# A change to a kernel

A Trainium2 kernel in raw Bass. Each change is traced through the code before it is run; then its result is given, and at the end why.

## The inputs

From the reference program:

~~~python
kernel_name = 'mk_adaln_ffn_d2_seqx_r4_3d198b'
~~~

The reference program's inputs, by name, type and shape:

~~~text
x: float32 [32, 64, 1024]
cond_128: float32 [32, 128]
fside_S_0: float32 [64]
L0_cond_W0: float32 [128, 128]
L0_cond_b0: float32 [128]
L0_cond_W1: float32 [128, 128]
L0_cond_b1: float32 [128]
L0_cond_W2: float32 [128, 8]
L0_cond_b2: float32 [8]
L0_cond_weight: float32 [8, 64, 64, 1]
L0_cond_bias_k: float32 [8, 64]
L0_ffn_weight: float32 [1024, 1024]
L0_ffn_bias: float32 [1024]
L0_ffn_gate_w: float32 [8, 1024]
L0_ffn_in_channel_scale: float32 [8, 1024]
L0_ffn_out_channel_scale: float32 [8, 1024]
L1_cond_weight: float32 [64, 16, 9]
L1_cond_c_weight: float32 [64, 128]
L1_ffn_W: float32 [1024, 1024]
L1_ffn_b: float32 [1024]
L1_ffn_Wq: float32 [256, 1024]
L1_ffn_Wk: float32 [256, 1024]
L1_ffn_A: float32 [8, 16, 1024]
L1_ffn_Bm: float32 [8, 1024, 16]
~~~

## The kernel

This version passes the check below. Parts that the changes do not touch are left out, as marked.

~~~python
from contextlib import ExitStack
import concourse.bass as bass
from concourse import mybir
F32 = mybir.dt.float32
F32R = mybir.dt.float32r
ALU = mybir.AluOpType
ACT = mybir.ActivationFunctionType
AX = mybir.AxisListType
P = 128
B, S, H = 32, 64, 1024
TILES = B * S // P
PAIRS = TILES // 2
L8 = H // P
HALF = 512
E = 8
K8 = 8
R = 16
DK = 32
GROUPS, CG, TAPS = 4, 16, 9
NBG = 2 * GROUPS
NB = P + 1
NQK = 2 * E * DK
NA = E * R
NH = (NQK + NA) // 2
NW = 2 * NH + HALF
EP = 32
C_W0, C_CT, C_B0, C_B1 = 0, 128, 160, 161
C_W1, C_W2, C_CW = 162, 290, 298
C_GATE, C_ID, C_SEL = 362, 618, 746
C_RLO, C_SLO, C_SSG = 754, 755, 756
C_END = 757
PRODUCTS = ((0, 0), (0, 1), (1, 0))
TURN_AT, BLOCK_AT, SUM_AT, CONV0_AT = 7, 18, 26, 8
SIGNS_FIRST = 4
LORA_AT = 11
R_B2, R_FS, R_BK = 0, 8, 72
R_HALF, R_TILE, R_END = 136, 264, 392
def adaln_ffn_kernel(nc, x, consts, rows, mix, wsign, scales, bias0, toep, wearly, wlate, bm, bias1, out):
    x1_dram = nc.dram_tensor("x1_scratch", (TILES * P, H), F32, kind="Internal").ap()
    rows_dram = nc.dram_tensor("token_rows_scratch", (2, B, S), F32, kind="Internal").ap()
    aggb_row = rows_dram[0:1].rearrange("a b s -> a (b s)")
    ctx_row = rows_dram[1:2].rearrange("a b s -> a (b s)")
    ctx = ExitStack()
    with ctx:
        def sb(name, shape, dt=F32):
            return ctx.enter_context(nc.sbuf_tensor(name, shape, dt))
        def sem(name):
            return ctx.enter_context(nc.semaphore(name))
        def sems(name):
            return [sem(f"{name}{p}") for p in range(2)]
        cst = sb("cst", [P, C_END])
        rws = sb("rws", [64, R_END])
        late = sb("late", [P, 2 * L8 * HALF], F32R)
        early = sb("early", [P, 2, L8, NW], F32R)
        lora = sb("lora", [P, 2, H], F32R)
        band = sb("band", [P, 2 * GROUPS, P])
        late_raw = sb("late_raw", [P, 2, H])
        stage = sb("stage", [P, 2, NW])
        scale_w = sb("scale_w", [P, HALF], F32R)
        parts = sb("parts", [P, 2, 2, L8, P], F32R)
        y_t = sb("y_t", [P, 2, L8, P])
        work = sb("work", [P, 3, H])
        xs = sb("xs", [P, 2, H])
        raw = sb("raw", [P, 2, NBG, NB])
        mix_w = sb("mix_w", [P, S, K8])
        weighted = sb("weighted", [P, S, K8])
        agg = sb("agg", [P, 2, S])
        att_bc = sb("att_bc", [P, TILES, K8])
        bias_bc = sb("bias_bc", [P, H])
        row_bc = sb("row_bc", [P, 2, P])
        routing = sb("routing", [P, P])
        routing_hi = sb("routing_hi", [P, P], F32R)
# ... lines 73 to 78 left out
        hid = sb("hid", [P, 2, B])
        att = sb("att", [B, 64])
        att_t = sb("att_t", [K8, B])
        tok_rows = sb("tok_rows", [B, 2, S])
        signs = late[:, :].rearrange("p (c n) -> p c n", c=L8)
        wlate_s = late[:, :].rearrange("p (a c n) -> p a c n", a=2, c=L8)
        z_t = y_t[:, 0, :, :]
        os_sb = work[:, 0, :]
        resid = work[:, 1:3, :]
        sign_src = [stage[:, 0, 0:H], stage[:, 1, 0:H], late_raw[:, 0, :], late_raw[:, 1, :], os_sb,
                    band[:, :, :].rearrange("p a n -> p (a n)"), resid[:, 0, :], resid[:, 1, :]]
        att_tiles = wh[0:B, :].rearrange("b (t k) -> b t k", t=TILES)
        att_rep = qk[0:K8, :, :].rearrange("k a n -> k (a n)").rearrange("k (b r) -> k b r", b=4)
        late_src = [late_raw[:, 0, :], late_raw[:, 1, :], stage[:, 1, 0:H], xs[:, 0, :]]
        ident = cst[:, C_ID:C_ID + P]
        bank = [ctx.enter_context(nc.psum_tensor(f"bank{k}", [P, HALF], F32)) for k in range(8)]
        consts_loaded = [sem(f"consts_loaded{k}") for k in range(3)]
        rows_loaded = sem("rows_loaded")
        mix_loaded = sem("mix_loaded")
        scales_loaded = sem("scales_loaded")
# ... lines 99 to 110 left out
        ctx_done = sem("ctx_done")
        att_step = sem("att_step")
        att_exp = sem("att_exp")
        att_turned = sem("att_turned")
        att_t_ready = sem("att_t_ready")
        aggb_done = sem("aggb_done")
        tok_rows_ready = sem("tok_rows_ready")
        att_rep_ready = sem("att_rep_ready")
        att_tiled = sem("att_tiled")
        att_spread = sem("att_spread")
        att_bc_ready = sem("att_bc_ready")
        first_rows_done = sem("first_rows_done")
        first_rows_ready = sem("first_rows_ready")
        sign_loaded = [sem(f"sign_loaded{c}") for c in range(L8)]
        signs_ready = sem("signs_ready")
        agg_weighted = sem("agg_weighted")
        agg_ready = sem("agg_ready")
# ... lines 128 to 181 left out
        def tile_rows(dram, t):
            return dram[bass.ds(t * P, P), :]
        @block.sync
        def _(sp):
            def load_x(i, p):
                sp.dma_start(xs[:, p, :], tile_rows(x, 2 * i + p)).then_inc(x_loaded[p], 16)
            def load_row(row, i, p, loaded):
                src = row[0:1, bass.ds((2 * i + p) * P, P)]
                sp.dma_start(row_bc[:, p, :], src.broadcast_to([P, P])).then_inc(loaded[p], 16)
            def load_stage(p, src, n):
                sp.dma_start(stage[:, p, 0:n], src).then_inc(stage_loaded[p], 16)
            def load_consts(k, lo, hi):
                sp.dma_start(cst[:, lo:hi], consts[:, lo:hi]).then_inc(consts_loaded[k], 16)
            def load_sign(c):
                sp.dma_start(sign_src[c], wsign[:, c, :]).then_inc(sign_loaded[c], 16)
            load_consts(0, C_W0, C_W1)
            sp.dma_start(rws[:, :], rows).then_inc(rows_loaded, 16)
            load_consts(2, C_GATE, C_END)
            load_x(0, 0)
            for c in range(3):
                load_sign(c)
            sp.dma_start(bias_bc[:, 0:HALF], scales).then_inc(scales_loaded, 16)
            load_sign(3)
            load_x(0, 1)
            for c in range(4, L8):
                load_sign(c)
            sp.wait_ge(tok_rows_ready, 2)
            sp.dma_start(rows_dram.rearrange("a b s -> b a s"), tok_rows[:, :, :]).then_inc(rows_stored, 16)
            def load_next(i, p, biased):
                sp.wait_ge(y_biased, biased)
                load_x(i, p)
                load_row(aggb_row, i, p, aggb_loaded)
            def load_again(i, p):
                sp.dma_start(resid[:, p, :], tile_rows(x, 2 * i + p)).then_inc(x_again_loaded[p], 16)
            sp.wait_ge(rows_stored, 16)
            load_next(1, 0, 2)
            for p in range(2):
                sp.wait_ge(signs_ready, 7 + p)
                load_again(0, p)
            sp.wait_ge(scale_ready, 1)
            sp.dma_start(bias_bc[:, :], bias0.broadcast_to([P, H])).then_inc(bias0_loaded, 16)
            load_next(1, 1, 4)
            late_pairs = wlate.rearrange("q (k c) n -> k q (c n)", c=2)
# ... lines 225 to 230 left out
            def store_x1(i, p):
                sp.wait_ge(x1_ready, 4 * i + 2 * p + 2)
                sp.dma_start(tile_rows(x1_dram, 2 * i + p), resid[:, p, :]).then_inc(x1_stored[p], 16)
            def replace_x1(i, p):
                store_x1(i, p)
                sp.wait_ge(x1_stored[p], 16 * (i + 1))
                load_again(i + 1, p)
            def next_chunk(i):
                sp.wait_ge(stage_hi[0], i + 1)
                sp.wait_ge(stage_lo[0], i + 1)
                load_stage(0, wearly[:, bass.ds(i + 1, 1), :].rearrange("p a n -> p (a n)"), NW)
# ... lines 242 to 254 left out
            sp.dma_start(stage[:, 1, 0:H], late_pairs[2]).then_inc(late_loaded[2], 16)
            sp.wait_ge(y_done, 2 * TILES - 2)
            sp.dma_start(xs[:, 0, :], late_pairs[3]).then_inc(late_loaded[3], 16)
            for p in range(2):
# ... lines 259 to 262 left out
            def load_raw(i, p):
                sp.wait_ge(x1_stored[p], 16 * (i + 1))
                src = tile_rows(x1_dram, 2 * i + p).rearrange("(n c) (l q) -> l c n q", c=CG, l=L8)
                half = L8 // 2
                for lo in range(2):
                    for l in range(half):
                        part = (lo * half + l) * CG
                        at = 1 - lo
                        sp.dma_start(raw[part:part + CG, p, :, at:at + P],
                                     src[(1 - lo) * half + l]).then_inc(raw_loaded[p], 16)
# ... lines 273 to 275 left out
            replace_x1(last - 1, 1)
            sp.wait_ge(xb_ready, 2 * TILES)
            sp.dma_start(bias_bc[:, :], bias1.broadcast_to([P, H])).then_inc(bias1_loaded, 16)
            store_x1(last, 0)
            store_x1(last, 1)
            def load_resid(i, p):
                sp.dma_start(resid[:, p, :], tile_rows(x1_dram, 2 * i + p)).then_inc(resid_loaded[p], 16)
# ... lines 283 to 285 left out
            def store_out(i, p, both):
                sp.wait_ge(out_ready, both)
                sp.dma_start(tile_rows(out, 2 * i + p), resid[:, p, :]).then_inc(out_stored[p], 16)
# ... lines 289 to 298 left out
            for h in range(2):
                sp.wait_ge(out_ready, 4 * last + 3 + h)
                cols = slice(h * HALF, (h + 1) * HALF)
                sp.dma_start(tile_rows(out, TILES - 1)[:, cols], resid[:, 1, cols]).then_inc(out_stored[1], 16)
            for p in range(2):
                sp.wait_ge(out_stored[p], 16 * (PAIRS + p))
        @block.tensor
        def _(pe):
            mm = nc.tensor.matmul
            pe.wait_ge(consts_loaded[0], 16)
            mm(bank[0][:, 0:B], cst[:, C_W0:C_W0 + P], cst[:, C_CT:C_CT + B], start=True, stop=True).then_inc(mlp_done, 1)
            pe.wait_ge(consts_loaded[1], 16)
            pe.wait_ge(mlp_act, 1)
            mm(bank[0][:, B:2 * B], cst[:, C_W1:C_W1 + P], hid[:, 0, :], start=True, stop=True).then_inc(mlp_done, 1)
            pe.wait_ge(mlp_act, 2)
            mm(bank[2][0:B, 0:K8], hid[:, 1, :], cst[:, C_W2:C_W2 + K8], start=True, stop=True).then_inc(mlp_done, 1)
            mm(bank[7][0:B, 0:S], cst[:, C_CT:C_CT + B], cst[:, C_CW:C_CW + S], start=True, stop=True).then_inc(ctx_done, 1)
            pe.wait_ge(consts_loaded[2], 16)
            pe.wait_ge(att_tiled, 1)
            mm(bank[2][:, 0:P], rws[0:B, R_HALF:R_HALF + P], wh[0:B, :], start=True, stop=True).then_inc(att_spread, 1)
            nc.tensor.transpose(bank[3][0:K8, 0:B], att[:, 32:32 + K8], ident[0:B, 0:B]).then_inc(att_turned, 1)
            bias_k = rws[0:K8, R_BK:R_BK + S]
            pe.wait_ge(att_t_ready, 1)
            mm(bank[5][0:B, 0:S], att_t[:, :], bias_k, start=True, stop=True).then_inc(aggb_done, 1)
            pe.wait_ge(att_rep_ready, 1)
            for b in range(4):
                last = mm(bank[4][:, b * S:(b + 1) * S], att_rep[:, b, :], bias_k, start=True, stop=True)
            last.then_inc(first_rows_done, 1)
            def inputs_of_y(i, p):
                pe.wait_ge(x_loaded[p], 16 * (i + 1))
                pe.wait_ge(agg_ready, 2 * i + p + 1)
            def product_y(i, p):
                for c in range(L8):
                    for b in range(2):
                        for g in range(2):
                            at = c * P + g * S
                            rows = slice(b * S, (b + 1) * S)
                            made = mm(bank[b][g * S:(g + 1) * S, c * S:(c + 1) * S], xs[rows, p, at:at + S],
                                      agg[rows, p, :], start=True, stop=True)
                        if c == L8 - 1:
                            made.then_inc(y_done, 1)
            def product_logits(i, p, first_tile=False):
                pe.wait_ge(y_biased, 4 * i + 2 * p + 2)
                if not first_tile:
                    pe.wait_ge(gate_exp, 2 * i + p)
                for c in range(L8):
                    at = slice(EP * (c % 4), EP * (c % 4) + EP)
                    made = mm(bank[2][at, 0:P], cst[:, C_GATE + c * EP:C_GATE + (c + 1) * EP], y_t[:, p, c, :],
                              start=(c < 4), stop=(c >= 4))
                made.then_inc(logits_made, 1)
            def sum_logits(i, p, first_tile=False):
                pe.wait_ge(logits_copied, 2 * i + p + 1)
                if not first_tile:
                    pe.wait_ge(u_ready, 4 * i + 2 * p - 1)
                mm(bank[2][:, 0:E], logits_t[:, :], cst[:, C_SEL:C_SEL + E], start=True, stop=True).then_inc(logits_done, 1)
            def turn_routing(i, p, first_tile=False):
                pe.wait_ge(routing_ready, 2 * i + p + 1)
                if not first_tile:
                    pe.wait_ge(u_ready, 4 * i + 2 * p)
                nc.tensor.transpose(bank[3][:, 0:P], routing[:, :], ident).then_inc(routing_turned, 1)
            def product_scales(i, p, first_tile=False, copied=1):
                pe.wait_ge(routing_split, 2 * i + p + 1)
                pe.wait_ge(logits_copied, 2 * i + p + copied)
                if not first_tile:
                    pe.wait_ge(out_scale_ready, 4 * i + 2 * p)
                for c in range(4):
                    for h in range(2):
                        rows = slice(32 * h, 32 * h + 32)
                        made = mm(bank[2 + h][:, c * P:(c + 1) * P], scale_w[rows, c * P:(c + 1) * P],
                                  routing_t[rows, :], start=True, stop=True)
                        if c == 3:
                            made.then_inc(in_scale_done, 1)
                    if c < 2:
                        rows = slice(64 + 32 * c, 96 + 32 * c)
                        mm(bank[6 + c][:, :], routing_t[rows, :], scale_w[rows, :], start=True,
                           stop=True).then_inc(out_scale_done, 1)
            def ffn0_step(i, p, k, first_tile=False):
                h, c, a = k // 16, k % 16 // 8 * 4 + k % 4, k % 8 // 4
                if k in (0, 8):
                    pe.wait_ge(u_hi, 4 * i + 2 * p + 1 + k // 8)
                if k in (4, 12):
                    pe.wait_ge(u_lo, 4 * i + 2 * p + 1 + k // 8)
                if k % 16 == 0 and not first_tile:
                    pe.wait_ge(scaled, 4 * i + 2 * p - 1 + h)
                if first_tile and h == 0 and a == 0:
                    pe.wait_ge(signs_ready, c + 1)
                last = mm(bank[4 + h][:, :], parts[:, p, a, c, :], signs[:, c, h * HALF:(h + 1) * HALF],
                          start=(k % 16 == 0), stop=(k % 16 == 15))
                if k % 16 == 15:
                    last.then_inc(ffn0_done, 1)
            inputs_of_y(0, 0)
            product_y(0, 0)
            inputs_of_y(0, 1)
            product_logits(0, 0, True)
            product_y(0, 1)
            sum_logits(0, 0, True)
            turn_routing(0, 0, True)
            pe.wait_ge(scale_ready, 1)
            product_scales(0, 0, True)
            def period0(i, p, one, two=None, three=None):
                for k in range(32):
                    if k == TURN_AT:
                        turn_routing(*one)
                    if k == BLOCK_AT:
                        if three:
                            inputs_of_y(*three)
                        if two:
                            product_logits(*two)
                        if three:
                            product_y(*three)
                        product_scales(*one, copied=2 if two else 1)
                    if k == SUM_AT and two:
                        sum_logits(*two)
                    ffn0_step(i, p, k)
            for k in range(32):
                if k == 6:
                    pe.wait_ge(u_ready, 1)
                    product_logits(0, 1)
                if k == 10:
                    inputs_of_y(1, 0)
                    sum_logits(0, 1)
                    product_y(1, 0)
                if k == 16:
                    turn_routing(0, 1)
                if k == 22:
                    inputs_of_y(1, 1)
                    product_logits(1, 0)
                    product_y(1, 1)
                    product_scales(0, 1, copied=2)
                if k == 28:
                    sum_logits(1, 0)
                ffn0_step(0, 0, k, True)
            period0(0, 1, (1, 0), (1, 1), (2, 0))
            with pe.Fori(1, PAIRS - 2) as i:
# ... lines 433 to 438 left out
            def inputs_of_conv(i, p):
                pe.wait_ge(raw_loaded[p], (i + 1) * (16 * L8))
            def product_conv(p, other):
                low, high = slice(0, S), slice(S, P)
                steps = ((low, 1, slice(0, P)), (high, 0, slice(0, P)), (low, 0, low), (high, 1, high))
                for n in range(NBG):
                    for k, (rows, s, cols) in enumerate(steps):
                        into = (bank[n // 4], bank[other + n // 4])[k % 2]
                        at = (n % 4) * P
                        for g in range(2):
                            last = mm(into[g * S:(g + 1) * S, at + cols.start:at + cols.stop],
                                      raw[rows, p, n, s + g * S:s + (g + 1) * S],
                                      band[rows, s * GROUPS + n % 4, cols], start=(k < 2), stop=(k >= 2))
                        if n % 4 == 3 and k >= 2:
                            last.then_inc(conv_done, 1)
            for k in range(32):
                if k == CONV0_AT:
                    pe.wait_ge(y_biased, 2 * TILES)
                    pe.wait_ge(band_loaded, 16)
                    pe.wait_ge(pads_zeroed, 2)
                    pe.wait_ge(u_ready, 2 * TILES)
                    inputs_of_conv(0, 0)
                    product_conv(0, 2)
                ffn0_step(last_i, 1, k)
            def z_step(dst, w, p, k, close=True):
                c, (a, b) = k // 3, PRODUCTS[k % 3]
                return mm(dst, parts[:, p, a, c, :], w(b, c), start=(k == 0), stop=(close and k == 23))
            def period1(i, p, ni, q, late_ready=None):
                pe.wait_ge(z_hi, 4 * i + 2 * p + 2)
                pe.wait_ge(z_lo, 4 * i + 2 * p + 2)
                for h in range(2):
                    for k in range(24):
                        if h == 1 and k == 12 and ni is not None:
                            inputs_of_conv(ni, q)
                            if late_ready:
                                pe.wait_ge(out_scale_ready, 2 * TILES)
                            else:
                                pe.wait_ge(out_ready, 4 * i + 2 * p)
# ... lines 477 to 480 left out
                if late_ready:
                    pe.wait_ge(scaled, 2 * TILES)
                o = [bank[4 + 2 * p], bank[5 + 2 * p]]
                for k in range(24):
# ... lines 485 to 490 left out
                def add_lora(h):
                    for k, (a, b) in enumerate(PRODUCTS):
                        last = mm(o[h][:, :], wh_t[:, a, :], lora[:, b, h * HALF:(h + 1) * HALF],
                                  start=False, stop=(k == 2))
                    last.then_inc(ffn1_done, 1)
# ... lines 496 to 506 left out
            pe.wait_ge(z_biased, 2)
            pe.wait_ge(u_ready, 2 * TILES)
            period1(0, 0, 0, 1, True)
            def gates(i, p):
                pe.wait_ge(qk_mult, 2 * i + p)
                pe.wait_ge(z_biased, 4 * i + 2 * p + 2)
            gates(0, 1)
            period1(0, 1, 1, 0)
            with pe.Fori(1, PAIRS - 1) as i:
                for p in range(2):
                    gates(i, p)
                    pe.wait_ge(out_ready, 4 * i + 2 * p - 2)
                    period1(i, p, i + p, 1 - p)
            gates(last_i, 0)
            pe.wait_ge(out_ready, 4 * last_i - 2)
            period1(last_i, 0, last_i, 1)
            gates(last_i, 1)
            pe.wait_ge(out_ready, 4 * last_i)
            period1(last_i, 1, None, None)
        @block.scalar
        def _(act):
            do = nc.scalar.activation
            act.dma_start(cst[:, C_W1:C_GATE], consts[:, C_W1:C_GATE]).then_inc(consts_loaded[1], 16)
            act.dma_start(mix_w[:, :, :], mix).then_inc(mix_loaded, 16)
            for k in range(2):
                act.wait_ge(mlp_done, k + 1)
                do(hid[:, k, :], bank[0][:, k * B:(k + 1) * B], ACT.Gelu,
                   bias=cst[:, C_B0 + k:C_B0 + k + 1]).then_inc(mlp_act, 1)
            act.wait_ge(att_step, 2)
            do(att[:, 16:16 + K8], att[:, 0:K8], ACT.Exp, bias=att[:, 8:9], accum_out=att[:, 9:10]).then_inc(att_exp, 1)
            act.wait_ge(att_turned, 1)
            do(att_t[:, :], bank[3][0:K8, 0:B], ACT.Copy).then_inc(att_t_ready, 1)
            do(att_rep[:, :, :], bank[3][0:K8, 0:4].rearrange("k (b a) -> k b a", a=1).broadcast_to([K8, 4, P]),
               ACT.Copy).then_inc(att_rep_ready, 1)
            act.wait_ge(first_rows_done, 1)
            do(row_bc[:, :, :].rearrange("p a n -> p (a n)"), bank[4][:, 0:2 * P], ACT.Copy).then_inc(first_rows_ready, 1)
            def take_signs(c):
                act.wait_ge(sign_loaded[c], 16)
                do(signs[:, c, :], sign_src[c], ACT.Sign).then_inc(signs_ready, 1)
            for c in range(SIGNS_FIRST - 1):
                take_signs(c)
            act.wait_ge(scales_loaded, 16)
            do(scale_w[:, :], bias_bc[:, 0:HALF], ACT.Copy, scale=cst[:, C_SSG:C_SSG + 1]).then_inc(scale_hi, 1)
            take_signs(SIGNS_FIRST - 1)
            def copy_logits(i, p):
                act.wait_ge(logits_made, 2 * i + p + 1)
                do(logits_t[:, :], bank[2][:, 0:P], ACT.Copy).then_inc(logits_copied, 1)
            def gate_exps(i, p):
                act.wait_ge(gate_max, 2 * i + p + 1)
                do(gate[:, 8:16], bank[2][:, 0:E], ACT.Exp, bias=gate[:, 0:1], accum_out=gate[:, 1:2]).then_inc(gate_exp, 1)
            def spread_routing(i, p):
                act.wait_ge(gate_rcp, 2 * i + p + 1)
                do(routing[:, :].rearrange("p (a e) -> p a e", e=E),
                   gate[:, 8:16].rearrange("p (a e) -> p a e", a=1).broadcast_to([P, P // E, E]), ACT.Copy,
                   scale=gate[:, 4:5]).then_inc(routing_ready, 1)
            def round_routing(i, p):
                act.wait_ge(routing_turned, 2 * i + p + 1)
                do(routing_hi[:, :], bank[3][:, 0:P], ACT.Copy).then_inc(routing_rounded, 1)
            def round_parts(i, p, src, ready, done, cols, halves=(0, 1)):
                for h in halves:
                    act.wait_ge(ready, 4 * i + 2 * p + h + 1)
                    do(cols(parts[:, p, 0], h), cols(src, h), ACT.Copy).then_inc(done, 1)
            by_block = lambda a, h: a[:, 4 * h:4 * h + 4, :]
            by_token = lambda a, h: a[:, :, 64 * h:64 * h + 64]
            def copy_out_scale(i, p, h, reused=True):
                act.wait_ge(out_scale_done, 4 * i + 2 * p + h + 1)
                if reused:
                    act.wait_ge(x1_ready, 4 * i + 2 * p - 1 + h)
                do(os_sb[:, h * HALF:(h + 1) * HALF], bank[6 + h][:, :], ACT.Copy).then_inc(out_scale_ready, 1)
            def round_stage(p, n, loaded, dst):
                act.wait_ge(stage_loaded[p], loaded)
                do(dst, stage[:, p, 0:n], ACT.Copy).then_inc(stage_hi[p], 1)
            def round_u(i, p, fresh=False):
                if not fresh:
                    act.wait_ge(ffn0_done, 4 * i + 2 * p - 2)
                round_parts(i, p, y_t[:, p], u_ready, u_hi, by_block)
            copy_logits(0, 0)
            take_signs(SIGNS_FIRST)
            gate_exps(0, 0)
            spread_routing(0, 0)
            take_signs(SIGNS_FIRST + 1)
            round_routing(0, 0)
            take_signs(SIGNS_FIRST + 2)
            act.wait_ge(signs_ready, SIGNS_FIRST + 3)
            round_u(0, 0, True)
            take_signs(SIGNS_FIRST + 3)
            copy_out_scale(0, 0, 0, False)
            copy_out_scale(0, 0, 1, False)
            copy_logits(0, 1)
            gate_exps(0, 1)
            spread_routing(0, 1)
            act.wait_ge(signs_ready, L8)
            round_routing(0, 1)
            copy_logits(1, 0)
            round_u(0, 1, True)
            gate_exps(1, 0)
            spread_routing(1, 0)
            copy_out_scale(0, 1, 0)
            round_stage(1, H, 16, lora[:, 0, :])
            def period0(i, p, one, two=None, chunk=None):
                if one:
# ... lines 608 to 620 left out
            period0(0, 1, (1, 0), (1, 1), 0)
            with act.Fori(1, PAIRS - 1) as i:
                period0(i, 0, (i, 1), (i + 1, 0))
                period0(i, 1, (i + 1, 0), (i + 1, 1), i)
            last = PAIRS - 1
            period0(last, 0, (last, 1))
            period0(last, 1, None, None, last)
            act.wait_ge(ffn0_done, 2 * TILES - 2)
            round_parts(0, 0, z_t, z_biased, z_hi, by_token)
            act.wait_ge(ffn0_done, 2 * TILES)
            for k in range(4):
                act.wait_ge(late_loaded[k], 16)
                do(wlate_s[:, 0, 2 * k:2 * k + 2, :].rearrange("p c n -> p (c n)"), late_src[k],
                   ACT.Copy).then_inc(late_hi, 1)
            def period1(i, p, ni, q):
                nq, n0 = NQK // 2, NH - NQK // 2
                act.wait_ge(qk_done, 4 * i + 2 * p + 1)
                do(qk[:, 0, 0:n0], bank[2][:, nq:NH], ACT.Copy).then_inc(k_copied, 1)
                act.wait_ge(qk_done, 4 * i + 2 * p + 2)
                do(qk[:, 0, n0:nq], bank[3][:, 0:nq - n0], ACT.Copy).then_inc(k_copied, 1)
                act.wait_ge(score_max, 4 * i + 2 * p + 2)
                do(gate[:, 16:24], gate[:, 24:32], ACT.Exp, bias=gate[:, 2:3], scale=float(DK) ** -0.5,
                   accum_out=gate[:, 3:4]).then_inc(score_exp, 1)
                if ni is not None:
                    round_parts(ni, q, z_t, z_biased, z_hi, by_token, (0,))
                act.wait_ge(wh_turned, 2 * i + p + 1)
                do(wh_t[:, 0, :], bank[3][:, NH:NH + P], ACT.Copy).then_inc(wh_hi, 1)
                if ni is not None:
                    round_parts(ni, q, z_t, z_biased, z_hi, by_token, (1,))
            with act.Fori(0, PAIRS - 1) as i:
                period1(i, 0, i, 1)
                period1(i, 1, i + 1, 0)
            last = PAIRS - 1
            period1(last, 0, last, 1)
            period1(last, 1, None, None)
        @block.vector
        def _(dve):
            v = nc.vector
            v.memset(raw[0:64, :, :, 0:1], 0.0).then_inc(pads_zeroed, 1)
            v.memset(raw[64:128, :, :, P:NB], 0.0).then_inc(pads_zeroed, 1)
            dve.wait_ge(rows_loaded, 16)
            dve.wait_ge(mlp_done, 3)
            v.tensor_tensor(att[:, 0:K8], bank[2][0:B, 0:K8], rws[0:B, R_B2:R_B2 + K8], ALU.add).then_inc(att_step, 1)
            dve.wait_ge(att_step, 1)
            v.tensor_reduce(att[:, 8:9], att[:, 0:K8], AX.X, ALU.max, negate=True).then_inc(att_step, 1)
            dve.wait_ge(att_exp, 1)
            v.reciprocal(att[:, 10:11], att[:, 9:10]).then_inc(att_step, 1)
            dve.wait_ge(att_step, 3)
            v.tensor_scalar(att[:, 32:32 + K8], att[:, 16:16 + K8], att[:, 10:11], None, ALU.mult).then_inc(att_step, 1)
            dve.wait_ge(att_step, 4)
            v.tensor_tensor(att_tiles, att[:, 32:32 + K8].rearrange("b (t k) -> b t k", t=1).broadcast_to([B, TILES, K8]),
                            rws[0:B, R_TILE:R_TILE + P].rearrange("b (t k) -> b t k", t=TILES), ALU.mult).then_inc(att_tiled, 1)
            dve.wait_ge(att_spread, 1)
            v.tensor_copy(att_bc[:, :, :].rearrange("p t k -> p (t k)"), bank[2][:, 0:P]).then_inc(att_bc_ready, 1)
            def mix_kernels(i, p, first_tile=False):
                t = 2 * i + p
                if not first_tile:
                    dve.wait_ge(agg_ready, t)
                v.tensor_tensor(weighted[:, :, :], mix_w[:, :, :], att_bc[:, bass.ds(t, 1), :].broadcast_to([P, S, K8]),
                                ALU.mult).then_inc(agg_weighted, 1)
                dve.wait_ge(agg_weighted, t + 1)
                v.tensor_reduce(agg[:, p, :], weighted[:, :, :], AX.X, ALU.add).then_inc(agg_ready, 1)
            dve.wait_ge(mix_loaded, 16)
            dve.wait_ge(att_bc_ready, 1)
            mix_kernels(0, 0, True)
            dve.wait_ge(ctx_done, 1)
            v.tensor_tensor(tok_rows[:, 1, :], bank[7][0:B, 0:S], rws[0:B, R_FS:R_FS + S], ALU.add).then_inc(tok_rows_ready, 1)
            dve.wait_ge(aggb_done, 1)
            v.tensor_copy(tok_rows[:, 0, :], bank[5][0:B, 0:S]).then_inc(tok_rows_ready, 1)
            def add_mix_bias(i, p, first_tiles=False):
                if first_tiles:
                    dve.wait_ge(first_rows_ready, 1)
                else:
                    dve.wait_ge(aggb_loaded[p], 16 * i)
                    dve.wait_ge(u_lo, 4 * i + 2 * p - 2)
                for b in range(2):
                    dve.wait_ge(y_done, 4 * i + 2 * p + b + 1)
                    tokens = slice(b * S, (b + 1) * S)
                    v.tensor_tensor(y_t[:, p, :, tokens], bank[b][:, :].rearrange("p (c t) -> p c t", c=L8),
                                    row_bc[:, p:p + 1, tokens].broadcast_to([P, L8, S]), ALU.add).then_inc(y_biased, 1)
            def route_max(i, p):
                dve.wait_ge(logits_done, 2 * i + p + 1)
                v.tensor_reduce(gate[:, 0:1], bank[2][:, 0:E], AX.X, ALU.max, negate=True).then_inc(gate_max, 1)
            def route_sum(i, p):
                dve.wait_ge(gate_exp, 2 * i + p + 1)
                v.reciprocal(gate[:, 4:5], gate[:, 1:2]).then_inc(gate_rcp, 1)
            def split_routing(i, p):
                dve.wait_ge(routing_rounded, 2 * i + p + 1)
                v.scalar_tensor_tensor(routing_t[:, :], routing_hi[:, :].bitcast(F32), cst[:, C_RLO:C_RLO + 1],
                                       bank[3][:, 0:P], ALU.mult, ALU.add).then_inc(routing_split, 1)
            def scale_in(i, p):
                for h in range(2):
                    dve.wait_ge(in_scale_done, 4 * i + 2 * p + h + 1)
                    y_h = y_t[:, p, 4 * h:4 * h + 4, :]
                    v.tensor_tensor(y_h, bank[2 + h][:, :].rearrange("p (c t) -> p c t", c=4), y_h,
                                    ALU.mult).then_inc(u_ready, 1)
            def take_rest(i, p, src, rounded, done, cols, halves=(0, 1)):
                for h in halves:
                    dve.wait_ge(rounded, 4 * i + 2 * p + h + 1)
                    v.tensor_tensor(cols(parts[:, p, 1], h), cols(src, h), cols(parts[:, p, 0], h).bitcast(F32),
                                    ALU.subtract).then_inc(done, 1)
            def scale_out(i, p, h):
                dve.wait_ge(ffn0_done, 4 * i + 2 * p + h + 1)
                dve.wait_ge(out_scale_ready, 4 * i + 2 * p + h + 1)
                o = os_sb[:, h * HALF:(h + 1) * HALF]
                v.tensor_tensor(o, bank[4 + h][:, :], o, ALU.mult).then_inc(scaled, 1)
            by_block = lambda a, h: a[:, 4 * h:4 * h + 4, :]
            by_token = lambda a, h: a[:, :, 64 * h:64 * h + 64]
            def rest_of_u(i, p, h):
                take_rest(i, p, y_t[:, p], u_hi, u_lo, by_block, (h,))
            add_mix_bias(0, 0, True)
            dve.wait_ge(scale_hi, 1)
            v.scalar_tensor_tensor(scale_w[:, :], bias_bc[:, 0:HALF], cst[:, C_SLO:C_SLO + 1], scale_w[:, :].bitcast(F32),
                                   ALU.mult, ALU.add).then_inc(scale_ready, 1)
            mix_kernels(0, 1)
            route_max(0, 0)
            route_sum(0, 0)
            split_routing(0, 0)
            scale_in(0, 0)
            rest_of_u(0, 0, 0)
            add_mix_bias(0, 1, True)
            rest_of_u(0, 0, 1)
            mix_kernels(1, 0)
            route_max(0, 1)
            route_sum(0, 1)
            mix_kernels(1, 1)
            add_mix_bias(1, 0)
            split_routing(0, 1)
            scale_out(0, 0, 0)
            scale_in(0, 1)
# ... lines 751 to 754 left out
            add_mix_bias(1, 1)
            mix_kernels(2, 0)
            def period0(i, p, before, one, two=None, three=None, four=None):
                scale_out(*before, 1)
                split_routing(*one)
                if four:
                    mix_kernels(*four)
                scale_out(i, p, 0)
                scale_in(*one)
# ... lines 764 to 780 left out
            def add_context(i, p, other, halves=(0, 1)):
                dve.wait_ge(ctx_loaded[p], 16 * (i + 1))
                dve.wait_ge(z_lo, 4 * i + 2 * p)
                by_group = lambda made: made[:, :].rearrange("p (n l c) -> p n l c", n=4, l=L8)
                for h in halves:
                    zt = z_t[:, :, 64 * h:64 * h + 64].rearrange("p l (n c) -> p n l c", c=CG)
                    add = row_bc[:, p:p + 1, 64 * h:64 * h + 64].rearrange("p l (n c) -> p n l c", c=CG)
                    dve.wait_ge(conv_done, 8 * i + 4 * p + 2 * h + 1)
                    v.tensor_tensor(zt, by_group(bank[h]), add.broadcast_to([P, 4, L8, CG]),
                                    ALU.add).then_inc(conv_halved, 1)
                    dve.wait_ge(conv_done, 8 * i + 4 * p + 2 * h + 2)
                    dve.wait_ge(conv_halved, 4 * i + 2 * p + h + 1)
                    v.tensor_tensor(zt, by_group(bank[other + h]), zt, ALU.add).then_inc(z_biased, 1)
            dve.wait_ge(u_lo, 2 * TILES)
            add_context(0, 0, 2)
            take_rest(0, 0, z_t, z_hi, z_lo, by_token)
            scale_out(last, 1, 0)
            scale_out(last, 1, 1)
            def rest_of_late(k):
                dve.wait_ge(late_hi, k + 1)
                cols = slice(2 * k, 2 * k + 2)
                hi, lo = (wlate_s[:, a, cols, :].rearrange("p c n -> p (c n)") for a in range(2))
                v.tensor_tensor(lo, late_src[k], hi.bitcast(F32), ALU.subtract).then_inc(late_lo, 1)
            rest_of_late(1)
            rest_of_late(3)
            def period1(i, p, ni, q):
                t1 = 2 * i + p + 1
                dve.wait_ge(k_copied, 2 * t1)
                v.tensor_tensor(qk[:, 1, :], bank[2][:, 0:NQK // 2], qk[:, 0, :], ALU.mult).then_inc(qk_mult, 1)
                dve.wait_ge(qk_mult, t1)
                v.tensor_reduce(gate[:, 24:32], qk[:, 1, :].rearrange("p (e d) -> p e d", e=E), AX.X,
                                ALU.add).then_inc(scores_ready, 1)
                dve.wait_ge(scores_ready, t1)
                v.tensor_reduce(gate[:, 5:6], gate[:, 24:32], AX.X, ALU.max, negate=True).then_inc(score_max, 1)
                dve.wait_ge(score_max, 2 * t1 - 1)
                v.tensor_scalar(gate[:, 2:3], gate[:, 5:6], float(DK) ** -0.5, None, ALU.mult).then_inc(score_max, 1)
                dve.wait_ge(score_exp, t1)
                v.reciprocal(gate[:, 6:7], gate[:, 3:4]).then_inc(score_rcp, 1)
                dve.wait_ge(score_rcp, t1)
                w = gate[:, 16:24].rearrange("p (e a) -> p e a", a=1).broadcast_to([P, E, R])
                v.scalar_tensor_tensor(wh[:, :].rearrange("p (e r) -> p e r", e=E), w, gate[:, 6:7],
                                       bank[3][:, NH - NA:NH].rearrange("p (e r) -> p e r", e=E),
                                       ALU.mult, ALU.mult).then_inc(wh_ready, 1)
                if ni is not None:
                    add_context(ni, q, 4 + 2 * q, (0,))
# ... lines 826 to 843 left out
        def _(pool):
            g = nc.gpsimd
            def add_bias0(i, p):
                pool.wait_ge(x_again_loaded[p], 16 * (i + 1))
                g.tensor_tensor(resid[:, p, :], resid[:, p, :], bias_bc[:, :], ALU.add).then_inc(xb_ready, 2)
            def make_x1(i, p, h):
                pool.wait_ge(xb_ready, 4 * i + 2 * p + 2)
                pool.wait_ge(scaled, 4 * i + 2 * p + h + 1)
                cols = slice(h * HALF, (h + 1) * HALF)
                g.tensor_tensor(resid[:, p, cols], os_sb[:, cols], resid[:, p, cols], ALU.add).then_inc(x1_ready, 1)
            def rest_of_stage(p, n, rounded, dst, hi):
                pool.wait_ge(stage_hi[p], rounded)
                g.tensor_tensor(dst, stage[:, p, 0:n], hi.bitcast(F32), ALU.subtract).then_inc(stage_lo[p], 1)
            def period0(before, now, chunk=None):
                make_x1(*before, 1)
                add_bias0(*now)
                if chunk is not None:
                    hi, lo = (early[:, a, bass.ds(chunk, 1), :].rearrange("p a n -> p (a n)") for a in range(2))
                    rest_of_stage(0, NW, chunk + 1, lo, hi)
                make_x1(*now, 0)
            pool.wait_ge(u_lo, 2)
            pool.wait_ge(bias0_loaded, 16)
            add_bias0(0, 0)
            make_x1(0, 0, 0)
            period0((0, 0), (0, 1), 0)
            rest_of_stage(1, H, 1, lora[:, 1, :], lora[:, 0, :])
            with pool.Fori(1, PAIRS) as i:
                period0((i - 1, 1), (i, 0))
                period0((i, 0), (i, 1), i)
            last = PAIRS - 1
            make_x1(last, 1, 1)
            for k in (0, 2):
                pool.wait_ge(late_hi, k + 1)
                hi, lo = (wlate_s[:, a, 2 * k:2 * k + 2, :].rearrange("p c n -> p (c n)") for a in range(2))
                g.tensor_tensor(lo, late_src[k], hi.bitcast(F32), ALU.subtract).then_inc(late_lo, 1)
            pool.wait_ge(bias1_loaded, 16)
            def add_bias1(i, p):
                pool.wait_ge(resid_loaded[p], 16 * (i + 1))
                g.tensor_tensor(resid[:, p, :], resid[:, p, :], bias_bc[:, :], ALU.add).then_inc(resid_ready, 1)
            with pool.Fori(0, PAIRS - 1) as i:
                for p in range(2):
                    add_bias1(i, p)
            add_bias1(last, 0)
            add_bias1(last, 1)
_INS = ["x", "consts", "rows", "mix", "wsign", "scales", "bias0", "toep", "wearly", "wlate", "bm", "bias1"]
def lay_out(a):
# ... lines 890 to 895 left out
    consts = z(P, C_END)
# ... lines 897 to 906 left out
    rows = z(64, R_END)
# ... lines 908 to 916 left out
    mix = np.tile(f["L0_cond_weight"].reshape(K8, S, S).transpose(2, 1, 0), (2, 1, 1))
    scales = np.concatenate([np.tile(perm(f[name], 1)[:, h * HALF:(h + 1) * HALF], (4, 1))
# ... lines 919 to 934 left out
def kernel(**inputs):
# ... lines 936 to 941 left out
    for name in _INS:
        a = np.ascontiguousarray(given[name])
        arrays[f"in_{name}"] = a
        args.append(nc.dram_tensor(f"in_{name}", a.shape, mybir.dt.from_np(a.dtype), kind="ExternalInput").ap())
    out = nc.dram_tensor("out_tokens", (TILES * P, H), F32, kind="ExternalOutput").ap()
# ... lines 947 to 951 left out
~~~

## The check

Each version is built for the chip and then run in the instruction-level simulator with its race detector on. The run must end, and the outputs must be finite and agree with the reference within bounds. A version can fail by a data race, a semaphore race, a deadlock, NaN or inf, wrong values, a read of memory that it has not written, or a refusal by the build. The simulator fills memory that was never written with NaN and refuses most reads of bytes that still belong to an earlier tile. The race detector takes semaphore waits and drains, with what follows from them, as order. Queue order serves between TensorE's matmuls and transposes, except in the row-tile case below; on another engine it does not order a compute instruction's write after an earlier compute instruction's read, whatever the distance. It also counts as data races, when nothing orders them, two engines on one PSUM bank and 32-partition quadrant, reads included; two matmuls from different row tiles of one tiling mode into one bank and quadrant; and two Pool instructions in which different Q7 cores both read or both write the same 16 partitions, the cores being counted from each operand's start partition. A wait on an engine's compute instruction covers its earlier compute instructions. Most reads of SBUF or PSUM bytes last written under another tensor's name are refused, padding included.

## Change 1, to the kernel above

~~~diff
--- before.py
+++ after.py
@@ -31,7 +31,6 @@
 C_END = 757
 PRODUCTS = ((0, 0), (0, 1), (1, 0))
 TURN_AT, BLOCK_AT, SUM_AT, CONV0_AT = 7, 18, 26, 8
-SIGNS_FIRST = 4
 LORA_AT = 11
 R_B2, R_FS, R_BK = 0, 8, 72
 R_HALF, R_TILE, R_END = 136, 264, 392
@@ -195,13 +194,14 @@
             def load_sign(c):
                 sp.dma_start(sign_src[c], wsign[:, c, :]).then_inc(sign_loaded[c], 16)
             load_consts(0, C_W0, C_W1)
-            sp.dma_start(rws[:, :], rows).then_inc(rows_loaded, 16)
+            load_consts(1, C_W1, C_GATE)
             load_consts(2, C_GATE, C_END)
             load_x(0, 0)
-            for c in range(3):
+            for c in range(2):
                 load_sign(c)
             sp.dma_start(bias_bc[:, 0:HALF], scales).then_inc(scales_loaded, 16)
-            load_sign(3)
+            for c in range(2, 4):
+                load_sign(c)
             load_x(0, 1)
             for c in range(4, L8):
                 load_sign(c)
@@ -316,14 +316,17 @@
             pe.wait_ge(consts_loaded[2], 16)
             pe.wait_ge(att_tiled, 1)
             mm(bank[2][:, 0:P], rws[0:B, R_HALF:R_HALF + P], wh[0:B, :], start=True, stop=True).then_inc(att_spread, 1)
+            pe.wait_ge(att_step, 4)
             nc.tensor.transpose(bank[3][0:K8, 0:B], att[:, 32:32 + K8], ident[0:B, 0:B]).then_inc(att_turned, 1)
             bias_k = rws[0:K8, R_BK:R_BK + S]
+            def first_rows(p):
+                pe.wait_ge(att_rep_ready, p + 1)
+                for b in range(2 * p, 2 * p + 2):
+                    last = mm(bank[4][:, b * S:(b + 1) * S], att_rep[:, b, :], bias_k, start=True, stop=True)
+                last.then_inc(first_rows_done, 1)
+            first_rows(0)
             pe.wait_ge(att_t_ready, 1)
             mm(bank[5][0:B, 0:S], att_t[:, :], bias_k, start=True, stop=True).then_inc(aggb_done, 1)
-            pe.wait_ge(att_rep_ready, 1)
-            for b in range(4):
-                last = mm(bank[4][:, b * S:(b + 1) * S], att_rep[:, b, :], bias_k, start=True, stop=True)
-            last.then_inc(first_rows_done, 1)
             def inputs_of_y(i, p):
                 pe.wait_ge(x_loaded[p], 16 * (i + 1))
                 pe.wait_ge(agg_ready, 2 * i + p + 1)
@@ -388,10 +391,11 @@
                     last.then_inc(ffn0_done, 1)
             inputs_of_y(0, 0)
             product_y(0, 0)
+            first_rows(1)
+            product_logits(0, 0, True)
+            sum_logits(0, 0, True)
             inputs_of_y(0, 1)
-            product_logits(0, 0, True)
             product_y(0, 1)
-            sum_logits(0, 0, True)
             turn_routing(0, 0, True)
             pe.wait_ge(scale_ready, 1)
             product_scales(0, 0, True)
@@ -526,7 +530,7 @@
         @block.scalar
         def _(act):
             do = nc.scalar.activation
-            act.dma_start(cst[:, C_W1:C_GATE], consts[:, C_W1:C_GATE]).then_inc(consts_loaded[1], 16)
+            act.dma_start(rws[:, :], rows).then_inc(rows_loaded, 16)
             act.dma_start(mix_w[:, :, :], mix).then_inc(mix_loaded, 16)
             for k in range(2):
                 act.wait_ge(mlp_done, k + 1)
@@ -535,19 +539,25 @@
             act.wait_ge(att_step, 2)
             do(att[:, 16:16 + K8], att[:, 0:K8], ACT.Exp, bias=att[:, 8:9], accum_out=att[:, 9:10]).then_inc(att_exp, 1)
             act.wait_ge(att_turned, 1)
+            def repeat_first(p):
+                pair = bank[3][0:K8, 2 * p:2 * p + 2].rearrange("k (b a) -> k b a", a=1)
+                do(att_rep[:, 2 * p:2 * p + 2, :], pair.broadcast_to([K8, 2, P]), ACT.Copy).then_inc(att_rep_ready, 1)
+            def copy_first(p):
+                act.wait_ge(first_rows_done, p + 1)
+                do(row_bc[:, p, :], bank[4][:, p * P:(p + 1) * P], ACT.Copy).then_inc(first_rows_ready, 1)
+            repeat_first(0)
             do(att_t[:, :], bank[3][0:K8, 0:B], ACT.Copy).then_inc(att_t_ready, 1)
-            do(att_rep[:, :, :], bank[3][0:K8, 0:4].rearrange("k (b a) -> k b a", a=1).broadcast_to([K8, 4, P]),
-               ACT.Copy).then_inc(att_rep_ready, 1)
-            act.wait_ge(first_rows_done, 1)
-            do(row_bc[:, :, :].rearrange("p a n -> p (a n)"), bank[4][:, 0:2 * P], ACT.Copy).then_inc(first_rows_ready, 1)
+            repeat_first(1)
+            copy_first(0)
             def take_signs(c):
                 act.wait_ge(sign_loaded[c], 16)
                 do(signs[:, c, :], sign_src[c], ACT.Sign).then_inc(signs_ready, 1)
-            for c in range(SIGNS_FIRST - 1):
+            for c in range(2):
                 take_signs(c)
             act.wait_ge(scales_loaded, 16)
             do(scale_w[:, :], bias_bc[:, 0:HALF], ACT.Copy, scale=cst[:, C_SSG:C_SSG + 1]).then_inc(scale_hi, 1)
-            take_signs(SIGNS_FIRST - 1)
+            copy_first(1)
+            take_signs(2)
             def copy_logits(i, p):
                 act.wait_ge(logits_made, 2 * i + p + 1)
                 do(logits_t[:, :], bank[2][:, 0:P], ACT.Copy).then_inc(logits_copied, 1)
@@ -581,15 +591,15 @@
                     act.wait_ge(ffn0_done, 4 * i + 2 * p - 2)
                 round_parts(i, p, y_t[:, p], u_ready, u_hi, by_block)
             copy_logits(0, 0)
-            take_signs(SIGNS_FIRST)
             gate_exps(0, 0)
             spread_routing(0, 0)
-            take_signs(SIGNS_FIRST + 1)
             round_routing(0, 0)
-            take_signs(SIGNS_FIRST + 2)
-            act.wait_ge(signs_ready, SIGNS_FIRST + 3)
+            take_signs(3)
+            take_signs(4)
+            act.wait_ge(signs_ready, 5)
             round_u(0, 0, True)
-            take_signs(SIGNS_FIRST + 3)
+            for c in range(5, L8):
+                take_signs(c)
             copy_out_scale(0, 0, 0, False)
             copy_out_scale(0, 0, 1, False)
             copy_logits(0, 1)
@@ -666,10 +676,10 @@
             dve.wait_ge(att_exp, 1)
             v.reciprocal(att[:, 10:11], att[:, 9:10]).then_inc(att_step, 1)
             dve.wait_ge(att_step, 3)
+            v.scalar_tensor_tensor(att_tiles, att[:, 16:16 + K8].rearrange("b (t k) -> b t k", t=1).broadcast_to([B, TILES, K8]),
+                                   att[:, 10:11], rws[0:B, R_TILE:R_TILE + P].rearrange("b (t k) -> b t k", t=TILES),
+                                   ALU.mult, ALU.mult).then_inc(att_tiled, 1)
             v.tensor_scalar(att[:, 32:32 + K8], att[:, 16:16 + K8], att[:, 10:11], None, ALU.mult).then_inc(att_step, 1)
-            dve.wait_ge(att_step, 4)
-            v.tensor_tensor(att_tiles, att[:, 32:32 + K8].rearrange("b (t k) -> b t k", t=1).broadcast_to([B, TILES, K8]),
-                            rws[0:B, R_TILE:R_TILE + P].rearrange("b (t k) -> b t k", t=TILES), ALU.mult).then_inc(att_tiled, 1)
             dve.wait_ge(att_spread, 1)
             v.tensor_copy(att_bc[:, :, :].rearrange("p t k -> p (t k)"), bank[2][:, 0:P]).then_inc(att_bc_ready, 1)
             def mix_kernels(i, p, first_tile=False):
@@ -685,11 +695,12 @@
             mix_kernels(0, 0, True)
             dve.wait_ge(ctx_done, 1)
             v.tensor_tensor(tok_rows[:, 1, :], bank[7][0:B, 0:S], rws[0:B, R_FS:R_FS + S], ALU.add).then_inc(tok_rows_ready, 1)
+            mix_kernels(0, 1)
             dve.wait_ge(aggb_done, 1)
             v.tensor_copy(tok_rows[:, 0, :], bank[5][0:B, 0:S]).then_inc(tok_rows_ready, 1)
             def add_mix_bias(i, p, first_tiles=False):
                 if first_tiles:
-                    dve.wait_ge(first_rows_ready, 1)
+                    dve.wait_ge(first_rows_ready, p + 1)
                 else:
                     dve.wait_ge(aggb_loaded[p], 16 * i)
                     dve.wait_ge(u_lo, 4 * i + 2 * p - 2)
@@ -732,7 +743,6 @@
             dve.wait_ge(scale_hi, 1)
             v.scalar_tensor_tensor(scale_w[:, :], bias_bc[:, 0:HALF], cst[:, C_SLO:C_SLO + 1], scale_w[:, :].bitcast(F32),
                                    ALU.mult, ALU.add).then_inc(scale_ready, 1)
-            mix_kernels(0, 1)
             route_max(0, 0)
             route_sum(0, 0)
             split_routing(0, 0)
~~~

### Trace

1. The hunks, in order.
- `SIGNS_FIRST` is removed.
- SP now loads consts chunk 1 in place of `rws`. Signs 0 and 1 precede `scales`; signs 2 and 3 follow it.
- PE gains `pe.wait_ge(att_step, 4)` before the `att` transpose. The four first-row matmuls into bank 4 become `first_rows(p)`, two each, with `att_rep_ready` and `first_rows_done` now counting to 2. `first_rows(0)` precedes the bank 5 matmul.
- PE runs `first_rows(1)` after `product_y(0, 0)`, and `sum_logits(0, 0)` before `product_y(0, 1)`.
- ACT loads `rws`. It splits the `att_rep` copy and the bank 4 to `row_bc` copy in two, and reorders the sign copies.
- DVE computes `att_tiles` with `scalar_tensor_tensor` from `att[:, 16:24]`, moves `mix_kernels(0, 1)` earlier, and waits `first_rows_ready` at `p + 1`.

2. Loads. Do all readers of `rws` and `cst` still wait? `rows_loaded` still gets 16 from one DMA, and DVE waits 16 before its first read. PE reads `rws` only after `att_tiled`, which DVE raises after that wait. Chunk 1 raises `consts_loaded[1]` by 16, and PE waits it before using `C_W1`. The Gelu biases sit at 160 and 161, in chunk 0 (0:162), which `mlp_done` covers. ACT's `C_SSG` is in chunk 2; ACT has passed `att_turned`, which follows PE's wait on `consts_loaded[2]`. All are covered.

3. `att_tiles`. The new instruction reads `att[:, 16:24]` (behind `att_exp`), `att[:, 10:11]` (behind `att_step` 3) and `rws`. All start at partition 0 in SBUF and are fp32; the scalar is [32, 1], and the shapes are [32, 16, 8]. It writes `wh[0:B]`, which PE reads after `att_tiled`. `att[:, 32:40]` is now written after `att_tiled`, so does the transpose read it too early? The added `pe.wait_ge(att_step, 4)` covers that write: the four increments come from DVE, each at its own count.

4. Bank 3 at the head. The transpose raises `att_turned`, and ACT then reads bank 3 three times: `repeat_first(0)`, `att_t`, `repeat_first(1)`. PE's next bank 3 write is `turn_routing(0, 0)`, behind `routing_ready` 1, a later ACT instruction. A wait on it covers the earlier three reads.

5. Bank 5. DVE reads it in the `tok_rows[:, 0, :]` copy. PE's next write there is `ffn0_step` with k = 16 of the first tile, far behind DVE's later `u_ready` increments as seen through `u_hi`. Ordered.

6. Bank 4, first half. PE's `first_rows(0)` waits `att_rep_ready` 1, writes `bank[4][:, 0:128]`, and raises `first_rows_done` to 1. ACT's `copy_first(0)` waits 1 and runs `do(row_bc[:, p, :], bank[4][:, p * P:(p + 1) * P], ACT.Copy)`, reading columns 0:128 on all 128 partitions and raising `first_rows_ready` to 1.

7. Bank 4, second half. PE's `first_rows(1)` waits `pe.wait_ge(att_rep_ready, 2)` and writes `bank[4][:, 128:256]` on all 128 partitions. Both halves lie in one 2 KiB bank, in all four quadrants. Does anything make `first_rows(1)` wait for `copy_first(0)` to finish reading?

8. PE's waits between the two calls, traced to their sources:
- `att_t_ready` 1: ACT's `att_t` copy, issued before `copy_first(0)`.
- `x_loaded[0]` 16: an SP DMA that waits on nothing of ACT's.
- `agg_ready` 1: DVE's `mix_kernels(0, 0)`. Before it DVE waits `rows_loaded`, `mlp_done`, `att_step`, `att_exp`, `att_spread`, `mix_loaded`, `att_bc_ready` and `agg_weighted`. ACT's latest contribution is `att_exp`, before the transpose.
- `att_rep_ready` 2: raised by `repeat_first(1)`, which stands one instruction ahead of `copy_first(0)` on ACT.

None of these comes from `copy_first(0)` or anything after it.

9. Could `first_rows_ready` reach PE another way? Its only waiter shown is DVE's `add_mix_bias`, which runs after `mix_kernels(0, 1)`. The result reaches PE through `y_biased` 2 in `product_logits(0, 0, True)`, placed after `first_rows(1)`. That is one call too late.

10. The access pair is therefore a PE write to bank 4 and an ACT read of bank 4, in the same quadrants, with no order between them. Disjoint columns do not help: the Trainium skill's PSUM page states that two engines on one bank and quadrant collide even where they touch disjoint columns. The old code made all four matmuls before the one ACT read, so it had no such pair. Every line on this path is printed.

11. Bank 4, later. `copy_first(1)` waits `first_rows_done` 2, after both matmul groups. PE's next bank 4 write is in `ffn0_step(0, 0, 0, True)`, behind `u_hi` from later ACT work. This pair is ordered.

12. Logits order. `product_logits(0, 0)` waits `y_biased` 2, so `product_y(0, 1)` may rewrite banks 0 and 1. `sum_logits(0, 0)` waits `logits_copied` 1 before writing bank 2, so ACT's read of bank 2 is done. Its `logits_done` feeds `route_max` on DVE. These are sound.

13. Signs. `os_sb` is source 4. `act.wait_ge(signs_ready, 5)` precedes `copy_out_scale(0, 0, 0, False)`, so that overwrite follows the read. Signs are taken in order 0 to 7, so SP's waits at 7 and 8 still cover sources 6 and 7 before `load_again`.

14. Deadlock. ACT's `copy_first(1)` needs `product_y(0, 0)`, which needs `agg_ready` 1 and `x_loaded[0]`; neither depends on that ACT point. `add_mix_bias(0, 0)` needs only `first_rows_ready` 1. `mix_kernels(0, 1)` waits `agg_ready` 1, already raised by DVE. No cycle appears.

15. Weighing. The rest of the head is ordered. The fault is the unordered `copy_first(0)` read against the `first_rows(1)` write in bank 4. It lacks a semaphore path on every schedule, although `product_y(0, 0)` may separate the two in time. A detector that takes only waits and drains, with what follows from them, as order should report it as a data race on a PSUM bank.

Verdict before the run: it fails with a data race (chance of passing: 5 in 100).

### Result

The version failed with a data race.

~~~text
PsumBankConflict: PSUM bank conflict (core 0): PE WRITE(bank4) and the earlier Activation READ(bank4) both use PSUM bank 4, partitions 0-31, and nothing orders them: the earlier instruction is Activation instruction #9 and engine PE is only synchronized with Activation instructions through #8.
Prior Instruction I-2411 : ACT Activation wait:S[first_rows_done]>=1 out=[dt.float32@row_bc_set:[[256, 128], [1, 128]]] in=[dt.float32@bank4_set:[[512, 128], [1, 128]], 0, 1, 0] func=ActivationFunctionType.Copy  update:S[first_rows_ready]++1
Current Instruction I-462 :  PE Matmult wait:S[att_rep_ready]>=2 out=[dt.float32@bank4_set+128:[[512, 128], [1, 64]]] in=[dt.float32@rws_set+72:[[392, 8], [1, 64]], dt.float32@qk_set+256:[[512, 8], [1, 128]]] start_tensor_calc=True stop_tensor_calc=True tile_size=(32, 128) tile_position=(0, 0) 
~~~

## Trying a fix

Steps 7 to 10 found this fault. Activation #9, named I-2411, is `copy_first(0)`; matmul I-462, writing `bank4_set+128`, opens `first_rows(1)`. Its wait on `att_rep_ready` 2 reaches only #8, `repeat_first(1)`. PE must wait for `first_rows_ready` 1.

~~~diff
--- before.py
+++ after.py
@@ -392,4 +392,5 @@
             inputs_of_y(0, 0)
             product_y(0, 0)
+            pe.wait_ge(first_rows_ready, 1)
             first_rows(1)
             product_logits(0, 0, True)
~~~

The added wait puts the bank 4 read of `copy_first(0)` before both matmuls of `first_rows(1)`. That copy needs only `first_rows_done` 1, raised earlier by PE, so no cycle arises. The second increment of `first_rows_ready` follows `first_rows_done` 2, hence the new wait, so no semaphore race is added. The remaining risk is a second fault in the reordered head or behind left-out lines; the printed pairs all look ordered, so a pass is likely. Chance of passing: 90 in 100.

The patched version passed the check.

The run confirms that the added order clears the race and that no second fault shows in the check; the patched version was not run on a chip. The patch cures the fault and keeps the change's split and reordering. It gives up overlap between `copy_first(0)` and the matmuls of `first_rows(1)`. By the code, moving `repeat_first(1)` behind `copy_first(0)` would also order the pair, but that is untested.

## Why change 1 failed

The deciding rule, from the PSUM page of the Trainium skill and the stated check, goes by bank and 32-partition quadrant, not by address. Before the change, all four first-row matmuls preceded the single ACT read, so one handoff protected the bank. On a chip `product_y(0, 0)` may keep the two accesses apart; if they overlap, the page gives `PSUM_COLLISION` and mostly wrong read data.

The trace in hindsight. The verdict before the run was right. Steps 7, 8, 9 and 10 decided it and hold: the missing wait, the sources of PE's other waits, the late arrival of `y_biased` 2, and the bank-wide collision rule.

Step 14 says that `add_mix_bias(0, 0)` "needs only `first_rows_ready` 1", which is too narrow: it also waits `y_done` 1 and 2. `product_y(0, 0)` raises those before `first_rows(1)`, so the finding of no cycle stands.

The pass of the patched version bears out the findings of steps 12 to 14 for the simulator check only. No step behind the verdict rested on left-out lines.

To carry over. When one PSUM handoff is split into pieces so that matmuls and copies interleave, check for each later matmul a wait that covers the other engine's earlier read of the same bank and quadrant, even where the columns are disjoint.
